# A change to a kernel

A Trainium2 kernel in raw Bass. Each change is traced through the code before it is run; then its result is given, and at the end why.

## The inputs

From the reference program:

~~~python
kernel_name = 'mk_adaln_d2_jaxref_r8_059e0f'
~~~

The reference program's inputs, by name, type and shape:

~~~text
L0_attn_x: float32 [1, 2048, 128]
L0_attn_norm_g: float32 [128]
L0_attn_norm_b: float32 [128]
L0_attn_qw: float32 [128, 128]
L0_attn_kw: float32 [128, 128]
L0_attn_vw: float32 [128, 128]
L0_attn_ow: float32 [128, 128]
L0_attn_ob: float32 [128]
L0_attn_ffn_norm_g: float32 [128]
L0_attn_ffn_norm_b: float32 [128]
L0_attn_w1: float32 [256, 128]
L0_attn_b1: float32 [256]
L0_attn_w2: float32 [128, 256]
L0_attn_b2: float32 [128]
L0_ffn_w_router: float32 [128, 8]
L0_ffn_w1: float32 [8, 128, 512]
L0_ffn_b1: float32 [8, 512]
L0_ffn_w2: float32 [8, 512, 128]
L0_ffn_b2: float32 [8, 128]
L0_c: float32 [1, 128]
L0_wmod: float32 [128, 768]
L1_attn_W_in: float32 [512, 128]
L1_attn_conv_w: float32 [256, 1, 4]
L1_attn_conv_b: float32 [256]
L1_attn_A_log: float32 [256, 16]
L1_attn_W_dt: float32 [256, 64]
L1_attn_b_dt: float32 [256]
L1_attn_W_B: float32 [16, 128]
L1_attn_W_C: float32 [16, 128]
L1_attn_W_out: float32 [128, 256]
L1_ffn_w_freq_real: float32 [128, 128]
L1_ffn_w_freq_imag: float32 [128, 128]
L1_ffn_bias: float32 [128]
L1_c: float32 [1, 128]
L1_wmod: float32 [128, 768]
~~~

## The kernel

This version passes the check below. Parts that the changes do not touch are left out, as marked.

~~~python
from contextlib import ExitStack
import numpy as np
import concourse.bass as bass
from concourse import mybir
ALU = mybir.AluOpType
ACT = mybir.ActivationFunctionType
AX = mybir.AxisListType
F32 = mybir.dt.float32
F32R = mybir.dt.float32r
BF16 = mybir.dt.bfloat16
P = 128
T = 2048
D = 128
TC = 512
NC = T // TC
NJ = TC // P
HEADS = 16
DH = D // HEADS
E = 8
HID = 512
NK = HID // P
NG = 6
NS = 16
DI = 256
ND = DI // P
# ... lines 26 to 29 left out
NR = DH // 2
# ... lines 31 to 33 left out
WIDTHS = [512, 512, 512, 512]
NL = len(WIDTHS)
ALONE = (NL * E - AHEAD) // 2 * 2
TOT = (ALONE + NP - 1) // NP * NP
COLS = ["norm_g", "norm_b", "ob", "ffn_g", "ffn_b", "b1_0", "b1_1", "b2", "conv_b0", "conv_b1",
        "b_dt0", "b_dt1", "c0", "c1", "gamma"]
COL = {n: i for i, n in enumerate(COLS)}
def build(nc, a, out):
    ctx = ExitStack()
    with ctx:
# ... lines 44 to 49 left out
        cols = sb("cols", [P, len(COLS)])
        ident = sb("ident", [P, P])
# ... lines 52 to 64 left out
        a_neg = sb("a_neg", [P, ND, NS])
        w_fft = sb("w_fft", [P, P])
        bias_row = sb("bias_row", [P, P])
        mods = sb("mods", [P, 8])
        gates = sb("gates", [P, 4, P])
# ... lines 70 to 76 left out
        wts = sb("wts", [P, NL, P])
# ... lines 78 to 81 left out
        ones = sbe("ones", [P, 8])
        group_avg = sbe("group_avg", [P, P])
        dft = sbe("dft", [P, 3, P])
# ... lines 85 to 88 left out
        w_o = sbe("w_o", [P, P])
        w_f1 = sbe("w_f1", [P, 2, P])
        w_f2 = sbe("w_f2", [P, 2, P])
        w_freq = sbe("w_freq", [P, 2, P])
        g_freq = sbe("g_freq", [P, 2, P])
        silu_c = sbe("silu_c", [P, 2])
        silu_cb = sbe("silu_cb", [P, 2, P])
# ... lines 96 to 112 left out
        nrm = sbe("nrm", [P, 2 * NJ])
        rnm = sbe("rnm", [P, 2 * NJ])
        x3T = sbe("x3T", [P, 2, TC])
        S = sbe("S", [P, DH, TC])
        q2 = sbe("q2", [P, 2, TC])
        rb = sbe("rb", [P, 4, TC])
        w_mod = S[:, 0:3, :].rearrange("p a b -> p (a b)").rearrange("p (l n) -> p l n", l=2)
        Qsb = sbe("Qsb", [P, 4, TC])
        ln0_x = Qsb[:, :, :].rearrange("p a (j d) -> p (a j) d", d=D)
        ZA = sbe("ZA", [P, 2, TC])
# ... lines 123 to 154 left out
        pO, pY0, pY1, pB = (ps(n) for n in ("pO", "pY0", "pY1", "pB"))
        pH01 = ctx.enter_context(nc.psum_tensor("pH01", [P, 2, TC], F32))
        pH0, pH1 = pH = [pH01[:, 0, :], pH01[:, 1, :]]
        pCT = ctx.enter_context(nc.psum_tensor("pCT", [P, 2, TC], F32))
        pC, pQ = pCT[:, 0, :], pCT[:, 1, :]
        pY = [pY0, pY1]
        PS = pH + pY
        pT = pH1
# ... lines 163 to 178 left out
        def tail_bank(c):
            return [(stage_bank(p, at)) for p, stages in later_stages() for at, stage, q, *_ in stages
                    if stage == "project" and q == c][0]
        def totals(p):
            return p + 1 - TOT
        def summed(c):
            return NP * (c + 1) <= TOT
        def sums(p):
# ... lines 187 to 198 stand in the diff
            mam_st mam_cd mam_bB mam_ub mam_dA mam_sc mam_z mam_zs  mam_y mam_y2 mam_o mam_x
            fft_o fft_b fft_x vec_chain act_chain pool_chain out_done""".split()
        s = {n: sem(n) for n in names}
# ... lines 202 to 208 stand in the diff
            def inner(p):
                c, k = divmod(p, NP)
                tail, front = c - 1, c + 1
                plan = []
                if 0 <= tail:
                    plan += [(1, "mid", "gate", tail), (2, "A", "project", tail), (2, "end", "tail_x", tail),
# ... lines 215 to 226 left out
                return [stage for when, *stage in plan if when == k]
# ... lines 228 to 231 left out
            last = NL - 1
            for stage in (("A", "total", NL * NP - 1), ("end", "gate", last), ("A", "project", last), ("end", "tail_x", last),
                          ("end", "bias", last), ("mid", "ln_last", last), ("A", "fill", 4),
                          ("A", "ln_turn", last, 2), ("A", "fill", 1), ("A", "fft", last)):
                yield (NL * NP, [stage])
        turns = [(0, 0)] + [(k[0], c) for _, stages in later_stages() for at, stage, c, *k in stages if stage == "ln_turn"]
# ... lines 238 to 249 stand in the diff
            sp.dma_start(w_f2[:, :, :], a["w_f2"]).then_inc(s["ld_ffn"], 16)
            sp.dma_start(w_router[:, :], a["w_router"]).then_inc(s["ld_moe"], 16)
            sp.dma_start(w_e1[:, :, :], a["w_e1"]).then_inc(s["ld_moe"], 16)
            sp.dma_start(w_e2[:, :, :], a["w_e2"]).then_inc(s["ld_moe"], 16)
            sp.dma_start(b_e1[:, :], a["b_e1"]).then_inc(s["ld_moe"], 16)
            sp.dma_start(b_e2[:, :, :], a["b_e2"]).then_inc(s["ld_moe"], 16)
            for n, t in (("w_in", w_in), ("w_dt", w_dt), ("w_bc", w_bc), ("w_out", w_out), ("a_log", a_neg),
                         ("w_freq", w_freq), ("conv_row", w_cx), ("part_row", part_row), ("later", later), ("dft", dft)):
                src = a[n].to_broadcast([P, ND, TAPS, P]) if n == "conv_row" else a[n]
                sp.dma_start(t[:], src).then_inc(s["ld_mam"], 16)
            ov = out.rearrange("(b p) d -> p b d", p=P)
            def store(c):
                sp.wait_ge(s["fft_x"], c + 1)
                sp.dma_start(rows_of(ov, c), outb[:, 0:blocks(c), :]).then_inc(s["out_done"], 16)
            for c in range(NL):
                w = WIDTHS[c]
                sp.wait_ge(s["mam_bcs"], c + 1)
                sp.dma_start(c_rows[c][:, 0:w], BCf[NS:2 * NS, c % 2, 0:w]).then_inc(s["mam_cd"], 16)
                sp.wait_ge(s["mam_cd"], 16 * (c + 1))
                for k in range(NP):
                    p = NP * c + k
                    if p >= NCB:
                        sp.wait_ge(s["mam_z"], 2 * (p - NCB + 1))
                    rows = c_rows[c:c + 1, 2 * k:2 * k + 2, 0:w].to_broadcast([P, 2, w])
                    q = p % NCB
                    sp.dma_start(Crow[:, 2 * q:2 * q + 2, 0:w], rows).then_inc(mam_c[q], 16)
# ... lines 276 to 278 left out
            sp.wait_ge(s["out_done"], 16 * NL)
        @block.gpsimd
        def _(pool):
            chain = [0]
            def link(ins):
                ins.then_inc(s["pool_chain"], 1)
                chain[0] += 1
                pool.wait_ge(s["pool_chain"], chain[0])
# ... lines 287 to 306 left out
            def output(p, o):
                m, w = 2 * p + o, WIDTHS[p // NP]
                c, k = divmod(p, NP)
                part = slice(2 * o, 2 * o + 2)
# ... lines 311 to 324 left out
                pool.tensor_tensor(Z, Hs[:, 2 * o:2 * o + 2, 0:w],
                                   Crow[:, 2 * (p % NCB) + o:2 * (p % NCB) + o + 1, 0:w].to_broadcast([P, ND, w]),
                                   ALU.mult).then_inc(s["mam_z"], 1)
                done["mam_z"] = m + 1
            def add_up(p):
# ... lines 330 to 336 left out
                pool.dma_start(Acc[:, c % 2, :, 0:w], [Zev, ZS][p % 2][:, :, 0:w], accum_op=ALU.add).then_inc(mam_s[p % 2], 16)
            link(pool.memset(mhalf[:, :], -0.5))
            pool.memset(ones[:, :], 1.0).then_inc(s["set_pool"], 1)
            for c in range(NC):
                jj = slice(c * NJ, (c + 1) * NJ)
                pool.wait_ge(s["ln_stats"], c + 1)
                link(pool.tensor_scalar(ln0_ve[:, jj], ln0_mv[:, jj, 1], EPS, None, ALU.add))
# ... lines 344 to 346 left out
            def expert_weights(q):
                if q == 0:
                    pool.wait_ge(s["ld_moe"], 16 * NMO)
                    pool.wait_ge(s["set_dve"], 3)
                gb = gates[:, 1:2, :]
                part = slice(E * NK // NC * q, E * NK // NC * (q + 1))
                pool.tensor_tensor(w_e2[:, part, :], w_e2[:, part, :], gb.to_broadcast([P, E * NK // NC, P]),
                                   ALU.mult).then_inc(s["set_pool"], 1)
                part = slice(E // NC * q, E // NC * (q + 1))
                pool.wait_ge(s["w_hi"], q + 1)
                pool.tensor_tensor(w_e1l[:, part, :], w_e1[:, part, :], w_e1h[:, part, :].bitcast(F32),
                                   ALU.subtract).then_inc(s["set_pool"], 1)
                if q == 0:
                    pool.tensor_tensor(b_e2[:, :, :], b_e2[:, :, :], gb.to_broadcast([P, NJ, P]),
                                       ALU.mult).then_inc(s["set_pool"], 1)
            pool.wait_ge(s["ld_mam"], 16 * NMA)
            pool.tensor_copy(sel[:, :], part_row[:, :]).then_inc(s["set_pool"], 1)
            for d in range(ND):
                pool.tensor_tensor(w_cx[:, d, :, :], w_cx[:, d, :, :], w_in[:, d:d + 1, :].to_broadcast([P, TAPS, P]),
                                   ALU.mult).then_inc(s["conv_w"], 1)
# ... lines 367 to 372 stand in the diff
                        pool.wait_ge(s["att_zs"], R)
                    pool.tensor_tensor(ZA[:, :, :], Qsb[:, 2 * (R % 2):2 * (R % 2) + 2, :], S[:, 2 * r:2 * r + 2, :],
                                       ALU.mult).then_inc(s["att_zo"], 1)
                    pool.wait_ge(s["att_zo"], R + 1)
                    if R >= 2:
                        pool.wait_ge(s["att_ow"], R - 1)
                    pool.tensor_tensor(ZAs[:, R % 2, :], ZA[:, 0, :], ZA[:, 1, :], ALU.add).then_inc(s["att_zs"], 1)
# ... lines 380 to 385 left out
            pool.tensor_tensor(w_out[:, :, :], w_out[:, :, :], gates[:, 2:3, :].to_broadcast([P, ND, P]),
                               ALU.mult).then_inc(s["set_pool"], 1)
            ln(0)
            def bias(c):
# ... lines 390 to 393 left out
                pool.tensor_tensor(outb[:, 0:J, :], rows_of(X, c), bias_row[:, None, :].to_broadcast([P, J, D]),
                                   ALU.add).then_inc(s["fft_b"], 1)
# ... lines 396 to 402 left out
            def rows(c):
# ... lines 404 to 410 left out
                link(pool.tensor_copy(st, bc))
                link(pool.tensor_tensor(st[32:64, :], bc[32:64, :], st[32:64, :], ALU.subtract))
                link(pool.tensor_tensor(P1[64:96, 0:w], bc[64:96, :], st[64:96, :], ALU.subtract))
# ... lines 414 to 416 left out
            def gate(c):
# ... lines 418 to 424 left out
                pool.tensor_tensor(Acc[:, c % 2, 0:2, 0:w], Acc[:, c % 2, 0:2, 0:w], Acc[:, c % 2, 2:4, 0:w],
                                   ALU.add).then_inc(s["mam_zs"], 1)
                pool.wait_ge(s["mam_zs"], c + 1)
                done["mam_zs"] = c + 1
                for d in range(ND):
                    pool.tensor_tensor(y2[:, d, 0:w], Acc[:, c % 2, d, 0:w], half_of(gz, c)[:, d, :],
                                       ALU.mult).then_inc(s["mam_y2"], 1)
# ... lines 432 to 445 left out
        def _(vec):
            chain = [0]
            L = [0]
            def link(ins):
                ins.then_inc(s["vec_chain"], 1)
                chain[0] += 1
                vec.wait_ge(s["vec_chain"], chain[0])
# ... lines 453 to 455 left out
            def ln_stats(c):
# ... lines 457 to 461 left out
                link(ins)
# ... lines 463 to 465 left out
            def ln_last(c):
# ... lines 467 to 469 left out
                for j in range(blocks(c)):
                    ins = vec.tensor_scalar(ln_x[:, j, :], rows_of(X, c)[:, j, :], ln_mv[:, j, 0:1], ln_rs[:, j:j + 1],
                                            ALU.subtract, ALU.mult)
                ins.then_inc(s["ln_xn"], 1)
            def gn(g, gamma, beta):
                link(vec.bn_aggr(gn_mv[:, :], gn_st[:, :, :].rearrange("p c k -> p (c k)")))
                vec.tensor_copy(gn_me[:, 0:1], gn_mv[:, 0:1])
                vec.scalar_tensor_tensor(gn_me[:, 1:2], gn_mv[:, 0:1], gn_mv[:, 0:1], gn_mv[:, 1:2],
                                         ALU.mult, ALU.add).then_inc(s["gn_m"], 1)
                vec.wait_ge(s["gn_mm"], g + 1)
                link(vec.tensor_copy(gn_g[:, :], pO[:, 0:2]))
                link(vec.scalar_tensor_tensor(gn_ve[:, :], gn_g[:, 0:1], gn_g[:, 0:1], gn_g[:, 1:2],
                                              ALU.mult, ALU.subtract))
                vec.tensor_scalar(gn_ve[:, :], gn_ve[:, :], -1.0, EPS, ALU.mult, ALU.add).then_inc(s["gn_v"], 1)
                vec.wait_ge(s["gn_r"], g + 1)
                link(vec.tensor_tensor(gn_sb[:, 0:1], gn_rs[:, :], col(gamma), ALU.mult))
                link(vec.scalar_tensor_tensor(gn_sb[:, 1:2], gn_g[:, 0:1], gn_sb[:, 0:1], col(beta),
                                              ALU.mult, ALU.subtract))
                vec.tensor_scalar(gn_sb[:, 1:2], gn_sb[:, 1:2], -1.0, None, ALU.mult).then_inc(s["gn_ready"], 1)
            def ln0_stats(c):
                vec.wait_ge(ld_x[c], 16)
                for j in range(c * NJ, (c + 1) * NJ):
                    ins = vec.bn_stats(ln0_st[:, j, :], X[:, j, :])
                link(ins)
                for j in range(c * NJ, (c + 1) * NJ):
                    ins = vec.bn_aggr(ln0_mv[:, j, :], ln0_st[:, j, :])
                ins.then_inc(s["ln_stats"], 1)
            def modulation(l):
                vec.wait_ge(s["mod_mm"], 2 * l + 2)
                vec.tensor_copy(mods[:, 4 * l:4 * l + 4], [pT, pB][l][:, 0:4])
# ... lines 500 to 562 stand in the diff
                    if c:
                        vec.wait_ge(s["att_zo"], R - NR + 1)
                    for o in range(2):
                        i = 2 * r + o
                        vec.wait_ge(s["att_kb"], 2 * R + o + 1)
                        sig(vec.tensor_tensor(pH[o][:, :], pH[o][:, :], vp[:, :], ALU.mult), "att_u", 2 * R + o + 1)
# ... lines 569 to 589 stand in the diff
                sig(vec.tensor_tensor(Xc, Xc, j4([pB, pC][c % 2][:, :]), ALU.add), "ffn_x1", c + 1)
            for c in range(NC):
                vec.wait_ge(s["ffn_o"], c + 1)
                if c >= 2:
                    vec.wait_ge(s["ffn_tok"], c - 1)
                vec.scalar_tensor_tensor(x3T[:, c % 2, :], pY[c % 2][:, :], col("b2"), hT[:, c, :], ALU.add,
                                         ALU.add).then_inc(s["ffn_x3"], 1)
# ... lines 597 to 601 left out
            def route(c, b):
# ... lines 603 to 606 left out
                def over(v):
                    return v[:, :, None].to_broadcast([P, J, E])
                link(vec.tensor_reduce(mx, logits, AX.X, ALU.max))
                vec.tensor_tensor(lg[:, 0:J, :], logits, over(mx), ALU.subtract).then_inc(s["moe_lg"], 1)
                vec.wait_ge(s["moe_ex"], c + 1)
                link(vec.tensor_reduce(sm, ex[:, 0:J, :], AX.X, ALU.add))
                link(vec.reciprocal(rs, sm))
                link(vec.tensor_tensor(pr[:, 0:J, :], ex[:, 0:J, :], over(rs), ALU.mult))
                full = [P, J, E, E]
                G, M = cmp_[:, 0, 0:J, :, :], cmp_[:, 1, 0:J, :, :]
                link(vec.tensor_tensor(G, pr[:, 0:J, None, :].to_broadcast(full), pr[:, 0:J, :, None].to_broadcast(full), ALU.is_gt))
                link(vec.tensor_tensor(M, G, later[:, None, :, 0:E].to_broadcast(full), ALU.mult))
                link(vec.tensor_tensor(G, M, M.rearrange("p t i j -> p t j i"), ALU.subtract))
                link(vec.tensor_reduce(rank[:, 0:J, :], G, AX.X, ALU.add))
                link(vec.tensor_tensor(rank[:, 0:J, :], rank[:, 0:J, :], later[:, None, :, E].to_broadcast([P, J, E]), ALU.is_lt))
                sig(vec.tensor_tensor(wts[:, c, 0:J * E].rearrange("p (t e) -> p t e", e=E), rank[:, 0:J, :], pr[:, 0:J, :],
                                      ALU.mult), "moe_w", c + 1)
            def weigh(c, b):
                vec.wait_ge(s["moe_bias"], c + 1)
                Xc = rows_of(X, c)
                sig(vec.tensor_tensor(Xc, Xc, tokens(PS[b], c), ALU.add), "moe_xb", c + 1)
            def moe_acc(g):
                c, e = divmod(g, E)
                vec.wait_ge(s["moe_g2"], NK * (g + 1))
                for j in range(blocks(c)):
                    Xj = rows_of(X, c)[:, j, :]
                    ins = vec.scalar_tensor_tensor(Xj, pO[:, j * P:(j + 1) * P], wts[:, c, j * E + e:j * E + e + 1], Xj,
# ... lines 634 to 640 left out
            def products(m):
# ... lines 642 to 644 left out
                vec.tensor_tensor(pU[:, :, 0:w], half_of(u, c), pB[:, None, 0:w].to_broadcast([P, ND, w]),
                                  ALU.mult).then_inc(s["mam_ub"], 1)
            def scans(m):
# ... lines 648 to 654 left out
                for d in range(ND):
                    vec.tensor_tensor_scan(Hs[:, 2 * o + d, 0:w], dA[:, 4 * (p % 2) + 2 * o + d, 0:w], pU[:, d, 0:w],
                                           HL[:, d, n:n + 1] if c else 0.0, ALU.mult, ALU.add).then_inc(s["mam_sc"], 1)
# ... lines 658 to 660 left out
            def gate(c):
# ... lines 662 to 664 left out
                for d in range(ND):
                    vec.tensor_tensor(y2[:, d, 0:WIDTHS[c]], pY[d][:, 0:WIDTHS[c]], half_of(gz, c)[:, d, :], ALU.mult).then_inc(s["mam_y2"], 1)
            def tail_x(c):
                vec.wait_ge(s["mam_o"], c + 1)
                Xc = rows_of(X, c)
                sig(vec.tensor_tensor(Xc, Xc, tokens(PS[tail_bank(c)], c), ALU.add), "mam_x", c + 1)
            def fft(c, b):
# ... lines 672 to 674 left out
                sig(vec.tensor_tensor(ob, tokens(PS[b], c), ob, ALU.add), "fft_x", c + 1)
            vec.memset(h3T[:, 0:HALO], 0.0).then_inc(s["mam_hist"], 1)
            def run(p, stages, last):
                for at, stage, c, *k in stages:
# ... lines 679 to 681 left out
                    if stage in ("ln_stats", "ln_last", "step", "gate", "tail_x"):
                        {"ln_stats": ln_stats, "ln_last": ln_last, "step": step, "gate": gate, "tail_x": tail_x}[stage](c)
                    elif stage in ("route", "weigh", "fft"):
                        {"route": route, "weigh": weigh, "fft": fft}[stage](c, b)
# ... lines 686 to 698 left out
        @block.scalar
        def _(act):
            chain = [0]
            L = [0]
            def link(ins):
# ... lines 704 to 714 stand in the diff
                w = WIDTHS[c]
                if high is not None:
                    act.wait_ge(s["h2_lo"], c)
                    act.wait_ge(s["moe_rt"], c)
                    nc.scalar.activation(high, PS[b][:, 0:w], ACT.Identity, bias=mods[:, m:m + 1],
# ... lines 720 to 723 left out
            act.wait_ge(s["set_dve"], 1)
# ... lines 725 to 728 left out
            L[0] = NC
            def xn_of(k, c):
                act.wait_ge(s["gn_ready"], k + 1)
                if c >= 2:
                    act.wait_ge(s["att_qkv" if k == 0 else "ffn_h"], (3 if k == 0 else 2) * (c - 1))
# ... lines 734 to 759 stand in the diff
                    act.wait_ge(s["att_qb"], R + 1)
# ... lines 761 to 768 stand in the diff
                    act.wait_ge(s["ld_moe"], 16 * NMO)
                part = slice(E // NC * c, E // NC * (c + 1))
                nc.scalar.copy(w_e1h[:, part, :], w_e1[:, part, :]).then_inc(s["w_hi"], 1)
            act.wait_ge(s["ld_mam"], 16 * NMA)
            nc.scalar.activation(a_neg[:, :, :], a_neg[:, :, :], ACT.Exp).then_inc(s["exp_A"], 1)
            act.wait_ge(s["set_dve"], 3)
            xn_of(1, 0)
            for c in range(NC):
                if c + 1 < NC:
                    xn_of(1, c + 1)
                for m in range(2):
# ... lines 780 to 782 left out
                    nc.scalar.activation(h1[:, 2 * (c % 2) + m, :], pH[m][:, :], ACT.Silu,
# ... lines 784 to 789 left out
            def turn(c, b):
                act.wait_ge(s["moe_wt"], c + 1)
                nc.scalar.copy(wT[:, :], PS[b][:, P:2 * P]).then_inc(s["moe_wts"], 1)
            def x_part(c, d, b):
# ... lines 794 to 798 left out
                if d and c + 1 < NL:
                    nc.scalar.copy(h3T[:, 0:HALO], h3T[:, w:w + HALO]).then_inc(s["mam_hist"], 1)
            def rows(c, b):
# ... lines 802 to 805 left out
                nc.scalar.copy(BCf[:, c % 2, 0:w], PS[b][0:96, 0:w]).then_inc(s["mam_bcs"], 1)
# ... lines 807 to 825 left out
            def decays(p):
# ... lines 827 to 831 left out
                for r in range(4):
                    n = 2 * k + r // 2
                    nc.scalar.activation(dA[:, 4 * (p % 2) + r, 0:WIDTHS[c]], half_of(dt, c)[:, r % 2, :], ACT.Exp,
                                         scale=a_neg[:, r % 2, n:n + 1]).then_inc(s["mam_dA"], 1)
            def turned(c, which, b):
                ln([h2T, h4T, h4T][which][:, 0:WIDTHS[c]], c, 2 + 2 * which, b, None if which else h2h[:, c, 0:WIDTHS[c]])
            def run(p, stages, places):
                for at, stage, c, *k in stages:
                    if at not in places:
                        continue
                    if stage in ("ln_turn", "route", "turn", "x_part", "rows", "dt_part", "z_part"):
                        {"ln_turn": turned, "route": route, "turn": turn, "x_part": x_part, "rows": rows, "dt_part": dt_part,
                         "z_part": z_part}[stage](c, *k, stage_bank(p, at))
# ... lines 845 to 855 left out
        def _(pe):
            mm = nc.tensor.matmul
# ... lines 858 to 863 left out
            def ln(c, b):
                use(b, "ln_evac", L[0] + 1)
                pe.wait_ge(s["ln_xn"], L[0] + 1)
                for j in range(blocks(c)):
                    ins = nc.tensor.transpose(PS[b][:, j * P:(j + 1) * P], ln_x[:, j, :], ident[:, :])
                ins.then_inc(s["ln_tr"], 1)
                L[0] += 1
# ... lines 871 to 879 stand in the diff
                    mm([pT, pB][l][:, i:i + 1], wm(k), silu_c[:, l:l + 1], start=True, stop=True)
# ... lines 881 to 889 stand in the diff
                for j in range(NJ):
                    ins = nc.tensor.transpose(pCT[:, c % 2, j * P:(j + 1) * P], ln0_x[:, c * NJ + j, :], ident[:, :])
                ins.then_inc(s["ln_tr"], 1)
            L[0] = NC
            def warm(bank, n):
# ... lines 895 to 932 stand in the diff
            def out_part(R):
# ... lines 934 to 939 stand in the diff
                if R >= NR * NC:
# ... lines 941 to 978 stand in the diff
            def ffn_tok(c):
                pe.wait_ge(s["ffn_x3"], c + 1)
                if c >= 2:
                    pe.wait_ge(s["ffn_x1"], c - 1)
                for j in range(NJ):
                    ins = mm([pB, pC][c % 2][:, j * P:(j + 1) * P], x3T[:, c % 2, j * P:(j + 1) * P], diag_ga[:, :],
                             start=True, stop=True)
                ins.then_inc(s["ffn_tok"], 1)
            for c in range(NC):
                pe.wait_ge(s["xn_ready"], NC + c + 1)
# ... lines 989 to 999 stand in the diff
                        pe.wait_ge(s["ffn_x3"], c - 1)
                    ins = mm(pY[c % 2][:, :], w_f2[:, m, :], h1[:, 2 * (c % 2) + m, :], start=(m == 0), stop=(m == 1))
                ins.then_inc(s["ffn_o"], 1)
            ln(0, 1)
            ffn_tok(NC - 1)
            def route(c, b):
                pe.wait_ge(s["ln_evac"], E0[c])
                if c == 0:
                    pe.wait_ge(s["ld_moe"], 16 * NMO)
                h = h2T[:, :]
                use(b, "moe_lg", c + 1)
                for j in range(blocks(c)):
                    ins = mm(PS[b][:, j * E:(j + 1) * E], h[:, j * P:(j + 1) * P], w_router[:, :], start=True, stop=True)
                ins.then_inc(s["moe_rt"], 1)
            def turn(c, b):
                pe.wait_ge(s["moe_w"], c + 1)
                use(b, "moe_wts", c + 1)
                nc.tensor.transpose(PS[b][:, P:2 * P], wts[:, c, :], ident[:, :]).then_inc(s["moe_wt"], 1)
            def weigh(c, b):
                pe.wait_ge(s["moe_wts"], c + 1)
                use(b, "moe_xb", c + 1)
                for j in range(blocks(c)):
                    ins = mm(PS[b][:, j * P:(j + 1) * P], wT[:, :], b_e2[:, j, :], start=True, stop=True)
                ins.then_inc(s["moe_bias"], 1)
            def up(g, k):
                n = NK * g + k
                use(n % 2, "moe_g", n + 1)
                c, part, w = g // E, slice(k * P, (k + 1) * P), WIDTHS[g // E]
# ... lines 1028 to 1031 left out
                mm(pH[n % 2][:, 0:w], w_e1h[:, g % E, part], h2h[:, c, 0:w], start=True, stop=False)
                mm(pH[n % 2][:, 0:w], w_e1h[:, g % E, part], h2l[:, c, 0:w], start=False, stop=False)
                mm(pH[n % 2][:, 0:w], w_e1l[:, g % E, part], h2h[:, c, 0:w], start=False, stop=True).then_inc(s["moe_h"], 1)
# ... lines 1035 to 1084 left out
            def x_part(c, d, b):
# ... lines 1086 to 1091 left out
                for k in range(TAPS):
                    ins = mm(PS[b][:, 0:w], w_cx[:, d, k, :], h3T[:, k:k + w], start=(k == 0), stop=(k == TAPS - 1))
                ins.then_inc(s["mam_xp"], 1)
            def rows(c, b):
                pe.wait_ge(s["ln_evac"], E1[c])
                use(b, "mam_bcs", c + 1)
                mm(PS[b][0:96, 0:WIDTHS[c]], w_bc[:, :], h4T[:, 0:WIDTHS[c]], start=True, stop=True).then_inc(s["mam_bc"], 1)
            def dt_part(c, d, b):
                pe.wait_ge(s["ln_evac"], E1[c])
                use(b, "mam_dt", 2 * c + d + 1)
                mm(PS[b][:, 0:WIDTHS[c]], w_dt[:, d, :], h4T[:, 0:WIDTHS[c]], start=True, stop=True).then_inc(s["mam_dtp"], 1)
            def z_part(c, d, b):
                use(b, "mam_gz", 2 * c + d + 1)
                mm(PS[b][:, 0:WIDTHS[c]], w_in[:, ND + d, :], h4T[:, 0:WIDTHS[c]], start=True, stop=True).then_inc(s["mam_zp"], 1)
            def row_b(m):
# ... lines 1107 to 1109 left out
                    pe.wait_ge(s["mam_st"], c + 1)
                if m:
                    pe.wait_ge(s["mam_ub"], m)
                mm(pB[:, 0:w], sel[:, n:n + 1].to_broadcast([96, P]), ST[:, c % 2, 0:w], start=True, stop=True).then_inc(s["mam_bB"], 1)
            def total(p, o):
                if not 0 <= p < NL * NP or not alone(p):
# ... lines 1116 to 1122 stand in the diff
                    use(3, "mam_y", 1)
                Z = [Zev, ZS][p % 2]
                pe.wait_ge(s["mam_z"], 2 * p + o + 1)
                for d in range(ND):
                    ins = mm(pY[d][:, 0:w], ident[:, :], Z[:, 2 * o + d, 0:w], start=(k == 0 and o == 0),
                             stop=(k == NP - 1 and o == 1))
                if o:
                    ins.then_inc(s["mam_y"], 1)
            def fill(n):
                pe.wait_ge(s[held[2][0]], held[2][1])
                warm(pY0, n)
# ... lines 1134 to 1136 left out
            def project(c, b):
# ... lines 1138 to 1141 left out
                for j in range(blocks(c)):
                    for d in range(ND):
                        ins = mm(PS[b][:, j * P:(j + 1) * P], y2[:, d, j * P:(j + 1) * P], w_out[:, d, :],
                                 start=(d == 0), stop=(d == 1))
                ins.then_inc(s["mam_o"], 1)
            def fft(c, b):
                use(b, "fft_x", c + 1)
                pe.wait_ge(s["ln_evac"], E2[c])
                for j in range(blocks(c)):
                    ins = mm(PS[b][:, j * P:(j + 1) * P], h4T[:, j * P:(j + 1) * P], w_fft[:, :], start=True, stop=True)
# ... lines 1152 to 1155 left out
            def run(p, stages, places):
                for at, stage, *k in stages:
                    if at in places and stage in mine:
                        mine[stage](*k, stage_bank(p, at))
            for p, stages in later_stages():
                pair(p, stages)
def constants():
    n = np.arange(D)
    turn = 2 * np.pi * (np.outer(n, n) % D) / D
    dft = np.stack([np.cos(turn), np.sin(turn), -np.sin(turn)], 1).astype(np.float32)
# ... lines 1166 to 1173 left out
def kernel(**inputs):
# ... lines 1175 to 1183 left out
    cols = {
# ... lines 1185 to 1222 left out
~~~

## The check

Each version is built for the chip and then run in the instruction-level simulator with its race detector on. The run must end, and the outputs must be finite and agree with the reference within bounds. A version can fail by a data race, a semaphore race, a deadlock, NaN or inf, wrong values, a read of memory that it has not written, or a refusal by the build. The simulator fills memory that was never written with NaN and refuses most reads of bytes that still belong to an earlier tile. The race detector takes semaphore waits and drains, with what follows from them, as order. Queue order serves between TensorE's matmuls and transposes, except in the row-tile case below; on another engine it does not order a compute instruction's write after an earlier compute instruction's read, whatever the distance. It also counts as data races, when nothing orders them, two engines on one PSUM bank and 32-partition quadrant, reads included; two matmuls from different row tiles of one tiling mode into one bank and quadrant; and two Pool instructions in which different Q7 cores both read or both write the same 16 partitions, the cores being counted from each operand's start partition. A wait on an engine's compute instruction covers its earlier compute instructions. Most reads of SBUF or PSUM bytes last written under another tensor's name are refused, padding included.

## Change 1, to the kernel above

~~~diff
--- before.py
+++ after.py
@@ -187,12 +187,12 @@
             return len([q for q in range(min(p + 1, TOT)) if q % 2 == p % 2 and q % NP])
         def col(n):
             return cols[:, COL[n]:COL[n] + 1]
-        names = """ld_small ld_attn ld_ffn ld_moe ld_mam
+        names = """ld_cols ld_ident ld_mod0 ld_mod1 ld_small ld_attn ld_ffn ld_moe ld_mam
             silu_c_ready mod_mm set_cb set_dve set_pool w_hi h2_hi h2_lo fr_mm fr_sb fft_mm fft_w exp_A neg_A
             ln_stats ln_rstd ln_xn ln_tr ln_evac conv_w
             gn_m gn_mm gn_v gn_r gn_ready xn_ready
             att_pick att_qkv att_sq att_hi att_lo att_ss att_nr att_r att_rb att_rbs att_vp
-            att_kb att_qb att_qs att_u att_sc att_zo att_zs att_ow att_x2
+            att_kb att_qb att_qs att_u att_sc att_zo att_zs att_zl att_ow att_x2
             ffn_h ffn_silu ffn_o ffn_x3 ffn_tok ffn_x1
             moe_rt moe_lg moe_ex moe_w moe_wt moe_wts moe_bias moe_xb moe_h moe_g moe_g2 moe_acc
             mam_hist mam_xp mam_zp mam_gz mam_dtp mam_bc mam_bcs mam_xc mam_dt mam_u
@@ -202,7 +202,7 @@
         ld_x = [sem(f"ld_x{c}") for c in range(NC)]
         mam_c = [sem(f"mam_c{i}") for i in range(NCB)]
         mam_s = [sem(f"mam_s{i}") for i in range(2)]
-        NSM, NAT, NFF, NMO, NMA = 6, 2, 2, 5, 10
+        NSM, NAT, NFF, NMO, NMA = 2, 2, 2, 5, 10
         c_rows = nc.dram_tensor("c_rows", (NL, NS, TC), F32).ap()
         block = ctx.enter_context(nc.Block())
         def later_stages():
@@ -238,12 +238,12 @@
         E0, E1, E2 = ({c: NC + i + 1 for i, (which, c) in enumerate(turns) if which == n} for n in range(3))
         @block.sync
         def _(sp):
-            sp.dma_start(cols[:, :], a["cols"]).then_inc(s["ld_small"], 16)
+            sp.dma_start(cols[:, :], a["cols"]).then_inc(s["ld_cols"], 16)
             xv = a["x"].rearrange("(c j p) d -> c p j d", c=NC, j=NJ)
             for c in range(NC):
                 sp.dma_start(X[:, c * NJ:(c + 1) * NJ, :], xv[c]).then_inc(ld_x[c], 16)
                 if c == 0:
-                    sp.dma_start(ident[:, :], a["ident"]).then_inc(s["ld_small"], 16)
+                    sp.dma_start(ident[:, :], a["ident"]).then_inc(s["ld_ident"], 16)
             sp.dma_start(w_qkv[:, :, :], a["w_qkv"]).then_inc(s["ld_attn"], 16)
             sp.dma_start(w_o[:, :], a["w_o"]).then_inc(s["ld_attn"], 16)
             sp.dma_start(w_f1[:, :, :], a["w_f1"]).then_inc(s["ld_ffn"], 16)
@@ -367,6 +367,8 @@
             for c in range(NC):
                 for r in range(NR):
                     R = NR * c + r
+                    if R == NR * NC - 1:
+                        break
                     pool.wait_ge(s["att_qs"], R + 1)
                     pool.wait_ge(s["att_sc"], 2 * R + 2)
                     if R:
@@ -500,63 +502,72 @@
                 link(vec.tensor_copy(gates[:, 2 * l:2 * l + 2, :], [pO, pY0][l][:, 0:256].rearrange("p (g d) -> p g d", g=2)))
                 mc = mods[:, 4 * l:4 * l + 4].rearrange("p (a b) -> p a b", b=2)[:, :, 1]
                 vec.tensor_scalar(mc, mc, 1.0, None, ALU.add).then_inc(s["set_dve"], 1)
-            def clamp_gates():
+            def gate_sizes():
                 link(vec.tensor_scalar(gate_t[:, :, :], gates[:, :, :], 0.0, 2.0, ALU.is_ge, ALU.mult))
                 link(vec.scalar_tensor_tensor(gates[:, :, :], gates[:, :, :], -1.0, gates[:, :, :], ALU.mult, ALU.max))
                 link(vec.tensor_scalar(gates[:, :, :], gates[:, :, :], 0.25, None, ALU.max))
+            def gate_signs():
                 link(vec.scalar_tensor_tensor(gates[:, :, :], gate_t[:, :, :], -1.0, gates[:, :, :], ALU.add, ALU.mult))
                 vec.tensor_tensor(diag_ga[:, :], ident[:, :], gates[:, 0, :], ALU.mult)
                 vec.tensor_tensor(bias_row[:, :], bias_row[:, :], gates[:, 3, :], ALU.mult).then_inc(s["set_dve"], 1)
-            ln0_stats(0)
-            vec.wait_ge(s["silu_c_ready"], 1)
-            vec.tensor_copy(silu_cb[:, 0, :], silu_c[:, 0:1].to_broadcast([P, P])).then_inc(s["set_cb"], 1)
-            vec.tensor_copy(silu_cb[:, 1, :], silu_c[:, 1:2].to_broadcast([P, P])).then_inc(s["set_cb"], 1)
-            for c in range(1, NC):
-                ln0_stats(c)
-            modulation(0)
-            for c in range(NC):
+            def ln0_apply(c):
                 vec.wait_ge(s["ln_rstd"], c + 1)
                 vec.wait_ge(s["ln_stats"], c + 1)
                 for j in range(c * NJ, (c + 1) * NJ):
                     ins = vec.tensor_scalar(ln0_x[:, j, :], X[:, j, :], ln0_mv[:, j, 0:1], ln0_rs[:, j:j + 1],
                                             ALU.subtract, ALU.mult)
                 ins.then_inc(s["ln_xn"], 1)
+            vec.wait_ge(s["silu_c_ready"], 1)
+            vec.tensor_copy(silu_cb[:, 0, :], silu_c[:, 0:1].to_broadcast([P, P])).then_inc(s["set_cb"], 1)
+            vec.tensor_copy(silu_cb[:, 1, :], silu_c[:, 1:2].to_broadcast([P, P])).then_inc(s["set_cb"], 1)
+            ln0_stats(0)
+            ln0_apply(0)
+            ln0_stats(1)
+            modulation(0)
+            ln0_stats(2)
+            ln0_stats(3)
+            for c in range(1, NC):
+                ln0_apply(c)
             L[0] = NC
-            modulation(1)
             for c in range(NC):
                 vec.wait_ge(s["ln_evac"], c + 1)
                 ins = vec.bn_stats(gn_st[:, c, :], hT[:, c, :])
             link(ins)
             gn(0, "norm_g", "norm_b")
+            modulation(1)
             def qk_parts(c):
-                for k in range(2):
-                    vec.wait_ge(s["att_hi"], 2 * c + k + 1)
-                    vec.wait_ge(s["att_sq"], 2 * c + k + 1)
+                for i, k in enumerate((1, 0)):
+                    vec.wait_ge(s["att_hi"], 2 * c + i + 1)
+                    vec.wait_ge(s["att_sq"], 2 * c + i + 1)
                     vec.tensor_tensor(qk_lo[:, 2 * (c % 2) + k, :], pY[k][:, :], qk_hi[:, 2 * (c % 2) + k, :].bitcast(F32),
                                       ALU.subtract).then_inc(s["att_lo"], 1)
-            def norms(c):
-                vec.wait_ge(s["att_nr"], c + 1)
-                link(vec.tensor_scalar(nrm[:, :], nrm[:, :], 1e-12, None, ALU.max))
-                vec.reciprocal(rnm[:, :], nrm[:, :]).then_inc(s["att_r"], 1)
+            def norms(c, i=None):
+                part = slice(0, 2 * NJ) if i is None else slice(NJ * i, NJ * i + NJ)
+                vec.wait_ge(s["att_nr"], 2 * c + (2 if i is None else i + 1))
+                n = nrm[:, part]
+                link(vec.scalar_tensor_tensor(n, n, 1e-12, n, ALU.max, ALU.max))
+                vec.reciprocal(rnm[:, part], n).then_inc(s["att_r"], 1)
             def values(c):
                 vec.wait_ge(s["att_qkv"], 3 * c + 3)
-                vec.wait_ge(s["att_rbs"], 2 * c + 2)
+                vec.wait_ge(s["att_rbs"], 2 * c + 1)
                 sig(vec.tensor_tensor(vp[:, :], pB[:, :], rb[:, 2 * (c % 2) + 1, :], ALU.mult), "att_vp", c + 1)
             def finish(c):
                 vec.wait_ge(s["att_ow"], NR * (c + 1))
+                vec.wait_ge(s["att_rbs"], 2 * c + 2)
                 link(vec.scalar_tensor_tensor(pO[:, :], pO[:, :], float(1.0 / np.sqrt(DH)), rb[:, 2 * (c % 2), :],
                                               ALU.mult, ALU.mult))
                 sig(vec.scalar_tensor_tensor(hT[:, c, :], pO[:, :], col("ob"), hT[:, c, :], ALU.add, ALU.add),
                     "att_x2", c + 1)
                 link(vec.bn_stats(gn_st[:, c, :], hT[:, c, :]))
-            vec.memset(wts[:, :, :], 0.0)
             vec.tensor_copy(pick[:, :, :].rearrange("p i (h v) -> p i h v", v=DH),
                             ident[:, :].rearrange("p (h i) -> p i h", i=DH)[:, :, :, None].to_broadcast([P, DH, HEADS, DH])
                             ).then_inc(s["att_pick"], 1)
+            gate_sizes()
             qk_parts(0)
-            clamp_gates()
-            norms(0)
+            norms(0, 0)
+            gate_signs()
             values(0)
+            norms(0, 1)
             for c in range(NC):
                 for r in range(NR):
                     R = NR * c + r
@@ -569,21 +580,28 @@
                         sig(vec.tensor_tensor_scan(S[:, i, :], col("gamma").to_broadcast([P, TC]), pH[o][:, :],
                                                    S[:, i, TC - 1:TC] if c else 0.0, ALU.mult, ALU.add),
                             "att_sc", 2 * R + o + 1)
+                        if r == 1 and o == 0 and c + 1 < NC:
+                            qk_parts(c + 1)
                         if r == 2 and o == 0 and c:
                             finish(c - 1)
-                    if c + 1 < NC and r < NR - 1:
-                        [qk_parts, norms, lambda c: None][r](c + 1)
+                        if r == 3 and o == 0 and c + 1 < NC:
+                            norms(c + 1)
                 if c + 1 < NC:
                     values(c + 1)
-            vec.wait_ge(s["fr_mm"], 2)
-            vec.tensor_copy(g_freq[:, 0, :], pH0[:, 0:P]).then_inc(s["fr_sb"], 1)
-            vec.tensor_copy(g_freq[:, 1, :], pH1[:, 0:P]).then_inc(s["fr_sb"], 1)
+            vec.wait_ge(s["att_qs"], NR * NC)
+            vec.wait_ge(s["att_zs"], NR * NC - 1)
+            vec.tensor_tensor(ZA[:, :, :], Qsb[:, 2:4, :], S[:, DH - 2:DH, :], ALU.mult).then_inc(s["att_zl"], 1)
             finish(NC - 1)
             gn(1, "ffn_g", "ffn_b")
+            vec.wait_ge(s["fr_mm"], 2)
+            vec.tensor_copy(g_freq[:, 0, :], pQ[:, 0:P]).then_inc(s["fr_sb"], 1)
+            vec.tensor_copy(g_freq[:, 1, :], pQ[:, P:2 * P]).then_inc(s["fr_sb"], 1)
+            vec.wait_ge(s["exp_A"], 1)
+            vec.scalar_tensor_tensor(a_neg[:, :, :], a_neg[:, :, :], -2.0, a_neg[:, :, :], ALU.mult,
+                                     ALU.add).then_inc(s["neg_A"], 1)
+            vec.memset(wts[:, :, :], 0.0)
             vec.wait_ge(s["fft_mm"], 1)
-            vec.scalar_tensor_tensor(w_fft[:, :], pH0[:, 0:P], 1.0 / D, gates[:, 3, :], ALU.mult, ALU.mult).then_inc(s["fft_w"], 1)
-            vec.wait_ge(s["exp_A"], 1)
-            vec.tensor_scalar(a_neg[:, :, :], a_neg[:, :, :], -1.0, None, ALU.mult).then_inc(s["neg_A"], 1)
+            vec.scalar_tensor_tensor(w_fft[:, :], pQ[:, 2 * P:3 * P], 1.0 / D, gates[:, 3, :], ALU.mult, ALU.mult).then_inc(s["fft_w"], 1)
             def ffn_x1(c):
                 vec.wait_ge(s["ffn_tok"], c + 1)
                 Xc = X[:, c * NJ:(c + 1) * NJ, :]
@@ -704,11 +722,11 @@
                 ins.then_inc(s["act_chain"], 1)
                 chain[0] += 1
                 act.wait_ge(s["act_chain"], chain[0])
-            act.dma_start(w_mod[:, 0, :], a["w_mod0"]).then_inc(s["ld_small"], 16)
+            act.dma_start(w_mod[:, 0, :], a["w_mod0"]).then_inc(s["ld_mod0"], 16)
             act.dma_start(group_avg[:, :], a["group_avg"]).then_inc(s["ld_small"], 16)
             act.dma_start(bias_row[:, :], a["fft_bias"].to_broadcast([P, P])).then_inc(s["ld_small"], 16)
-            act.dma_start(w_mod[:, 1, :], a["w_mod1"]).then_inc(s["ld_small"], 16)
-            act.wait_ge(s["ld_small"], 16 * NSM)
+            act.dma_start(w_mod[:, 1, :], a["w_mod1"]).then_inc(s["ld_mod1"], 16)
+            act.wait_ge(s["ld_cols"], 16)
             nc.scalar.activation(silu_c[:, :], cols[:, COL["c0"]:COL["c0"] + 2], ACT.Silu).then_inc(s["silu_c_ready"], 1)
             def ln(dest, c, m, b, high=None):
                 act.wait_ge(s["ln_tr"], L[0] + 1)
@@ -734,26 +752,28 @@
                 nc.scalar.activation(xn[:, c % 2, :], hT[:, c, :], ACT.Identity, bias=gn_sb[:, 1:2],
                                      scale=gn_sb[:, 0:1]).then_inc(s["xn_ready"], 1)
             def qk_parts(c):
-                for k in range(2):
-                    act.wait_ge(s["att_qkv"], 3 * c + k + 1)
+                for i, k in enumerate((1, 0)):
+                    act.wait_ge(s["att_qkv"], 3 * c + i + 1)
                     if c >= 2:
                         act.wait_ge(s["att_qb"], NR * (c - 1))
                     nc.scalar.copy(qk_hi[:, 2 * (c % 2) + k, :], pY[k][:, :]).then_inc(s["att_hi"], 1)
                     nc.scalar.activation(q2[:, k, :], pY[k][:, :], ACT.Square).then_inc(s["att_sq"], 1)
-            def norms(c):
-                act.wait_ge(s["att_ss"], c + 1)
-                nc.scalar.activation(nrm[:, :], pY1[:, 0:2 * NJ], ACT.Sqrt).then_inc(s["att_nr"], 1)
-            def spread(c):
-                for k in range(2):
-                    act.wait_ge(s["att_rb"], 2 * c + k + 1)
-                    if c >= 2:
-                        act.wait_ge(s["att_x2"], c - 1)
-                    nc.scalar.copy(rb[:, 2 * (c % 2) + k, :], pY[k][:, :]).then_inc(s["att_rbs"], 1)
+            def norms(c, i):
+                act.wait_ge(s["att_ss"], 2 * c + i + 1)
+                nc.scalar.activation(nrm[:, NJ * i:NJ * i + NJ], pY[1 - i][:, 0:NJ], ACT.Sqrt).then_inc(s["att_nr"], 1)
+            def spread(c, i):
+                act.wait_ge(s["att_rb"], 2 * c + i + 1)
+                if c >= 2:
+                    act.wait_ge(s["att_x2"], c - 1)
+                nc.scalar.copy(rb[:, 2 * (c % 2) + 1 - i, :], pY[1 - i][:, :]).then_inc(s["att_rbs"], 1)
+            act.wait_ge(s["ld_small"], 16 * NSM)
+            nc.scalar.activation(nrm[:, 0:1], group_avg[:, 0:1], ACT.Sqrt)
             xn_of(0, 0)
             qk_parts(0)
+            norms(0, 0)
+            spread(0, 0)
+            norms(0, 1)
             xn_of(0, 1)
-            norms(0)
-            spread(0)
             for c in range(NC):
                 for r in range(NR):
                     R = NR * c + r
@@ -761,8 +781,13 @@
                     if R >= 2:
                         act.wait_ge(s["att_zo"], R - 1)
                     nc.scalar.copy(Qsb[:, 2 * (R % 2):2 * (R % 2) + 2, :], pCT[:, :, :]).then_inc(s["att_qs"], 1)
-                    if c + 1 < NC and r < NR - 1:
-                        [qk_parts, norms, spread][r](c + 1)
+                    if R == 0:
+                        spread(0, 1)
+                    if c + 1 < NC and r == 0:
+                        qk_parts(c + 1)
+                    if c + 1 < NC and r >= 2:
+                        [norms, spread][r - 2](c + 1, 0)
+                        [norms, spread][r - 2](c + 1, 1)
                 if c + 2 < NC:
                     xn_of(0, c + 2)
                 if c == 0:
@@ -871,9 +896,9 @@
             def gn(g):
                 pe.wait_ge(s["gn_m"], g + 1)
                 mm(pO[:, 0:2], group_avg[:, :], gn_me[:, :], start=True, stop=True).then_inc(s["gn_mm"], 1)
-            pe.wait_ge(s["ld_small"], 16 * NSM)
-            pe.wait_ge(s["set_cb"], 2)
-            for l in range(2):
+            def modulation(l):
+                pe.wait_ge(s[["ld_mod0", "ld_mod1"][l]], 16)
+                pe.wait_ge(s["set_cb"], 2)
                 def wm(k):
                     return w_mod[:, l, k * P:(k + 1) * P]
                 for i, k in enumerate((0, 1, 3, 4)):
@@ -881,9 +906,11 @@
                 for i, k in enumerate((2, 5)):
                     ins = mm([pO, pY0][l][:, i * P:(i + 1) * P], silu_cb[:, l, :], wm(k), start=True, stop=True)
                     ins.then_inc(s["mod_mm"], 1)
+            modulation(0)
+            pe.wait_ge(s["ld_ident"], 16)
             for c in range(NC):
                 if c == 1:
-                    pe.wait_ge(s["set_dve"], 1)
+                    modulation(1)
                 if c >= 2:
                     pe.wait_ge(s["ln_evac"], c - 1)
                 pe.wait_ge(s["ln_xn"], c + 1)
@@ -895,38 +922,36 @@
                 for _ in range(n):
                     mm(bank[:, :], ident[:, :], X[:, 0:NJ, :], start=True, stop=True)
             warm(pH0, 2)
-            pe.wait_ge(s["set_dve"], 2)
+            pe.wait_ge(s["ld_small"], 16 * NSM)
+            pe.wait_ge(s["set_dve"], 1)
             gn(0)
             warm(pH0, 3)
             pe.wait_ge(s["ld_attn"], 16 * NAT)
             pe.wait_ge(s["set_pool"], 1)
-            pe.wait_ge(s["att_pick"], 1)
+            pe.wait_ge(s["set_dve"], 2)
             def qkv(c):
                 pe.wait_ge(s["xn_ready"], c + 1)
                 if c:
                     pe.wait_ge(s["att_rbs"], 2 * c)
-                for k in range(2):
+                for k in (1, 0):
                     mm(pY[k][:, :], w_qkv[:, k, :], xn[:, c % 2, :], start=True, stop=True).then_inc(s["att_qkv"], 1)
             def v_part(c):
                 if c:
                     pe.wait_ge(s["att_vp"], c)
                 mm(pB[:, :], w_qkv[:, 2, :], xn[:, c % 2, :], start=True, stop=True).then_inc(s["att_qkv"], 1)
-            def norms(c):
-                v_part(c)
-                pe.wait_ge(s["att_sq"], 2 * c + 2)
-                pe.wait_ge(s["att_lo"], 2 * c + 2)
-                for k in range(2):
-                    for j in range(NJ):
-                        ins = mm(pY1[:, k * NJ + j:k * NJ + j + 1], q2[:, k, j * P:(j + 1) * P], ones[:, 0:1],
-                                 start=True, stop=True)
+            def norms(c, i):
+                k = 1 - i
+                pe.wait_ge(s["att_sq"], 2 * c + i + 1)
+                pe.wait_ge(s["att_lo"], 2 * c + i + 1)
+                for j in range(NJ):
+                    ins = mm(pY[k][:, j:j + 1], q2[:, k, j * P:(j + 1) * P], ones[:, 0:1], start=True, stop=True)
                 ins.then_inc(s["att_ss"], 1)
-            def spread(c):
-                pe.wait_ge(s["att_r"], c + 1)
-                for k in range(2):
-                    for j in range(NJ):
-                        r = rnm[:, k * NJ + j:k * NJ + j + 1].to_broadcast([P, P])
-                        ins = mm(pY[k][:, j * P:(j + 1) * P], r, ident[:, :], start=True, stop=True)
-                    ins.then_inc(s["att_rb"], 1)
+            def spread(c, i):
+                pe.wait_ge(s["att_r"], c + 2 if c else i + 1)
+                for j in range(NJ):
+                    r = rnm[:, i * NJ + j:i * NJ + j + 1].to_broadcast([P, P])
+                    ins = mm(pY[1 - i][:, j * P:(j + 1) * P], r, ident[:, :], start=True, stop=True)
+                ins.then_inc(s["att_rb"], 1)
             def replicate(bank, c, k, i):
                 mm(bank, pick[:, i, :], qk_hi[:, 2 * (c % 2) + k, :], start=True, stop=False)
                 return mm(bank, pick[:, i, :], qk_lo[:, 2 * (c % 2) + k, :], start=False, stop=True)
@@ -934,6 +959,11 @@
                 c, r = divmod(R, NR)
                 if r == 0 and c:
                     pe.wait_ge(s["att_x2"], c)
+                if R == NR * NC - 1:
+                    pe.wait_ge(s["att_zl"], 1)
+                    mm(pO[:, :], w_o[:, :], ZA[:, 0, :], start=False, stop=False)
+                    mm(pO[:, :], w_o[:, :], ZA[:, 1, :], start=False, stop=True).then_inc(s["att_ow"], 1)
+                    return
                 pe.wait_ge(s["att_zs"], R + 1)
                 mm(pO[:, :], w_o[:, :], ZAs[:, R % 2, :], start=(r == 0), stop=(r == NR - 1)).then_inc(s["att_ow"], 1)
             def k_row(R, o):
@@ -941,38 +971,48 @@
                     return
                 c, r = divmod(R, NR)
                 if r == 0:
-                    pe.wait_ge(s["att_lo"], 2 * c + 2)
+                    pe.wait_ge(s["att_lo"], 2 * c + 1)
                 if R:
                     pe.wait_ge(s["att_sc"], 2 * R + o - 1)
                 replicate(pH[o], c, 1, 2 * r + o).then_inc(s["att_kb"], 1)
-            for stage in (qkv, norms, spread):
-                stage(0)
+            qkv(0)
+            v_part(0)
+            norms(0, 0)
+            pe.wait_ge(s["att_pick"], 1)
             k_row(0, 0)
+            spread(0, 0)
             k_row(0, 1)
+            norms(0, 1)
             for c in range(NC):
                 for r in range(NR):
                     R = NR * c + r
                     if R:
                         pe.wait_ge(s["att_qs"], R)
+                    if r == 0:
+                        pe.wait_ge(s["att_lo"], 2 * c + 2)
                     replicate(pC, c, 0, 2 * r)
                     replicate(pQ, c, 0, 2 * r + 1).then_inc(s["att_qb"], 1)
+                    if R == 0:
+                        spread(0, 1)
                     k_row(R + 1, 0)
-                    if c + 1 < NC and r < NR - 1:
-                        [qkv, norms, spread][r](c + 1)
+                    if c + 1 < NC and r == 0:
+                        qkv(c + 1)
+                    if c + 1 < NC and r == 2:
+                        v_part(c + 1)
+                    if c + 1 < NC and r >= 2:
+                        [norms, spread][r - 2](c + 1, 0)
+                        [norms, spread][r - 2](c + 1, 1)
                     k_row(R + 1, 1)
                     if R >= 2:
                         out_part(R - 2)
+            out_part(NR * NC - 2)
             pe.wait_ge(s["ld_mam"], 16 * NMA)
-            pe.wait_ge(s["att_sc"], 2 * NR * NC)
+            out_part(NR * NC - 1)
+            pe.wait_ge(s["att_qs"], NR * NC)
             for k in range(2):
-                mm(pH[k][:, 0:P], w_freq[:, k, :], dft[:, 0, :], start=True, stop=False)
-                mm(pH[k][:, 0:P], w_freq[:, 1 - k, :], dft[:, 1 + k, :], start=False, stop=True).then_inc(s["fr_mm"], 1)
-            out_part(NR * NC - 2)
-            pe.wait_ge(s["fr_sb"], 2)
-            mm(pH0[:, 0:P], g_freq[:, 0, :], dft[:, 0, :], start=True, stop=False)
-            mm(pH0[:, 0:P], g_freq[:, 1, :], dft[:, 2, :], start=False, stop=True).then_inc(s["fft_mm"], 1)
-            out_part(NR * NC - 1)
-            warm(pB, 3)
+                mm(pQ[:, k * P:k * P + P], w_freq[:, k, :], dft[:, 0, :], start=True, stop=False)
+                mm(pQ[:, k * P:k * P + P], w_freq[:, 1 - k, :], dft[:, 1 + k, :], start=False, stop=True).then_inc(s["fr_mm"], 1)
+            warm(pB, 2)
             gn(1)
             warm(pB, 3)
             pe.wait_ge(s["ld_ffn"], 16 * NFF)
@@ -989,11 +1029,13 @@
                 for m in range(2):
                     if c:
                         pe.wait_ge(s["ffn_silu"], 2 * c + m - 1)
-                    elif m == 0:
-                        pe.wait_ge(s["fft_w"], 1)
                     mm(pH[m][:, :], w_f1[:, m, :], xn[:, c % 2, :], start=True, stop=True).then_inc(s["ffn_h"], 1)
                 if c:
                     ffn_tok(c - 1)
+                else:
+                    pe.wait_ge(s["fr_sb"], 2)
+                    mm(pQ[:, 2 * P:3 * P], g_freq[:, 0, :], dft[:, 0, :], start=True, stop=False)
+                    mm(pQ[:, 2 * P:3 * P], g_freq[:, 1, :], dft[:, 2, :], start=False, stop=True).then_inc(s["fft_mm"], 1)
                 for m in range(2):
                     pe.wait_ge(s["ffn_silu"], 2 * c + m + 1)
                     if m == 0 and c >= 2:
@@ -1116,7 +1158,7 @@
                     return
                 c, k = divmod(p, NP)
                 w = WIDTHS[c]
-                if k == 0 and o == 0 and c:
+                if k == 0 and o == 0 and c and not summed(c - 1):
                     pe.wait_ge(s["mam_y2"], 2 * c)
                 if p == TOT and o == 0:
                     use(2, "mam_y", 1)
~~~

### Trace

1. Hunks in order.
- Names: adds `ld_cols`, `ld_ident`, `ld_mod0`, `ld_mod1`, `att_zl`; `NSM` goes 6 to 2.
- SP and ACT loads: one semaphore each for cols, ident, w_mod halves.
- Pool: `break` at R = 15.
- Vector: `clamp_gates` split, `ln0_apply`, modulation(1) after gn(0), key-before-query order, norms in halves, last ZA product, frequency work moved to pQ, `wts` memset moved, a_neg negation rewritten.
- ACT: norms/spread by half, a dummy Sqrt into `nrm[:, 0:1]`.
- PE: `modulation(l)`, halves, the two-matmul last `out_part`, frequency matmuls in pQ, the `fft_w` wait removed.
- `total`: the `mam_y2` wait made conditional.

2. Load counts. `ld_small` now carries only group_avg and bias_row, 32 = 16 * NSM. cols: ACT waits `ld_cols` 16, and Vector follows through `silu_c_ready`. ident: PE waits `ld_ident` before the transposes; Vector first reads it for `pick`, after `ln_evac`. bias_row: Vector reads it in `gate_signs`, after `gn_mm` 1, which PE issues behind `ld_small` 32. w_mod halves each have a PE wait. Every first read has its load behind it.

3. Does the start deadlock? Vector first does silu_cb, then stats(0), then apply(0), which waits for `ln_rstd` 1 from Pool after `ln_stats` 1. PE modulation(0) needs `set_cb` 2, already given. PE at c = 1 runs modulation(1) without the former `set_dve` 1 wait. l = 0 writes pT (pH1) and pO; l = 1 writes pB and pY0: no bank is shared with Vector's read of l = 0. gn(0) overwrites pO behind `set_dve` 1. qkv(0) overwrites pY0 behind `set_dve` 2, which Vector gives after gn(0), and gn(0) itself asks only for 1. No cycle.

4. S overlays w_mod: the first scan follows Vector's `mod_mm` 4. Qsb overlays ln0_x: ACT has waited all `ln_tr`. Both close.

5. Dummy Sqrt. It reads group_avg after ld_small 32 and writes nrm[:, 0:1] with no increment. Is norms(0,0)'s later write to nrm[:, 0:4] ordered after it? That waits `att_ss` 1, which PE gives after `att_sq` 1, an ACT instruction behind the dummy. Ordered.

6. First chunk, semaphore by semaphore.
- qkv gives att_qkv 1 (k = 1, pY1) and 2 (k = 0, pY0); v_part gives 3. ACT and Vector loop `enumerate((1, 0))` in the same order, so att_hi/sq/lo 1 mean keys.
- PE norms(0,0) waits sq 1, lo 1, overwrites pY1[:, 0:4]; ACT reads it and gives att_nr 1; Vector gives att_r 1; PE spread(0,0) writes pY1 behind att_r 1; ACT gives att_rbs 1, writing rb[:, 1]; values(0) reads rb[:, 1] on att_rbs 1.
- PE norms(0,1) comes after spread(0,0), as ACT's norms(0,1) comes after its spread(0,0). Vector norms(0,1) waits att_nr 2, gives att_r 2. PE spread(0,1) waits that at R = 0; ACT copies Qsb first, on att_qb 1, then spread(0,1). qkv(1) waits att_rbs 2. The chain advances.

7. Middle trip, c = 1 preparing chunk 2. r = 0: PE qkv(2) waits rbs 4; ACT qk_parts(2) waits att_qb 4, freeing qk_hi slot 0. Vector qk_parts(2) runs after scan (r 1, o 0). r = 2: v_part(2) waits att_vp 2; norms wait sq/lo 5 and 6; ACT gives att_nr 5, 6. r = 3: Vector norms(2) waits 6, gives att_r 4 (2 + 1 + 1); PE waits c + 2 = 4. ACT spread(2) waits att_x2 1.
At r = 2, Vector's finish(0) needs att_ow 4, from out_part(3), issued at R = 5; PE out_part(4) needs att_x2 1, later in the same r = 2 trip. No cycle.

8. Could a half be overwritten too early? nrm for chunk 2 is written after att_ss 5, behind PE spread(1), behind att_r 3, so Vector has read it. rnm is rewritten after att_nr 6, which follows PE's spread(1) reads. Reuse of pY waits for both rbs halves. q2 is rewritten after ACT has waited the earlier att_ss. xn slot reuse waits att_qkv 3(c-1), so the delayed v_part is included. finish gained `att_rbs` 2c + 2 for rb's query half. Order holds in each.

9. New operand check: `scalar_tensor_tensor(n, n, 1e-12, n, max, max)` gives max(n, 1e-12), all in SBUF on the same partitions; the -2a + a form gives -a. Both values match the old ones.

10. Last R = 15. Pool stops after R = 14: att_zo and att_zs reach 15. Visible waits ask at most att_zo 14 (ACT, R = 15) and 12 (Vector), att_zs 15. Vector waits att_qs 16 and att_zs 15, so ZA is free; Qsb slot 15 % 2 = 1 is 2:4, S rows 6:8 match. The scans before it are signalled through `sig`; its body is left out, but scans reading the product just written rest on the same call.
PE adds ZA[:, 0] and ZA[:, 1] with start False onto pO, which is the sum ZAs would have given; att_ow reaches 16 and finish(3) proceeds. w_o and ZA are declared with the same default type. Lines 380 to 385 are left out, so whether the break skips anything there cannot be read.

11. pQ. PE writes it after att_qs 16, ACT's last read of pCT. Two groups in one bank run one after the other, each completed; the Trainium skill's PSUM page says `first_mm` clears bits, not data, so columns 0:P survive. The third group, columns 2P:3P, waits fr_sb 2, after both Vector reads. Vector reaches fr_sb after gn(1), which PE serves before the FFN, so no cycle. Then exp_A: ACT gives it before xn_of(1,0). ffn_tok(1) uses pC, another bank.

12. The removed `fft_w` wait guarded pH0. FFN's first write to pH0/pH1 now follows att_zl 1, after the last scans. Does PE's fft read w_fft unordered? It follows ln_evac E2, downstream of ln_stats on Vector (of ln_last for the last chunk), after w_fft in queue; a later wait covers it.

13. wts memset, now before the w_fft op: the first route comes after ffn_x1, where Vector's own signals cover it, and PE's turn reads after moe_w. Initialised in time.

14. `total`: with chunk c-1 summed, Vector's gate never reads pY for it (Pool gate uses Acc). A chunk starting above TOT has c-1 unsummed, keeping the wait; one starting at p == TOT takes `use(2)` and `use(3)`. The helpers' bodies are partly left out, yet the skipped wait guards only an access that is absent.

15. Weighing: no printed line leaves a conflict, short count or cycle. The riskiest new access is Vector's write of ZA on R = 15, closed by `vec.wait_ge(s["att_zs"], NR * NC - 1)` and by PE's `att_zl` wait. The residual risk lies in the hidden Pool lines after the break. The forecast is that the version will pass.

Verdict before the run: it passes the check (chance of passing: 80 in 100).

### Result

The version passed the check. It also gave the right result on a Trainium2 chip.

## Why change 1 passed

A near version failed with a data race:

~~~text
PsumBankConflict: PSUM bank conflict (core 0): DVE READ(pY1) and the earlier Activation READ(pY1) both use PSUM bank 2, partitions 0-31, and nothing orders them: the earlier instruction is Activation instruction #13 and engine DVE is only synchronized with Activation instructions through #12.
Prior Instruction I-2250 : ACT Activation out=[dt.float32@q2_set+512:[[1024, 128], [1, 512]]] in=[dt.float32@pY1_set:[[512, 128], [1, 512]], 0, 1, 0] func=ActivationFunctionType.Square  update:S[att_sq]++1
[cut]
~~~

From that version to this one:

~~~diff
--- before.py
+++ after.py
@@ -539,4 +539,5 @@
                 for i, k in enumerate((1, 0)):
                     vec.wait_ge(s["att_hi"], 2 * c + i + 1)
+                    vec.wait_ge(s["att_sq"], 2 * c + i + 1)
                     vec.tensor_tensor(qk_lo[:, 2 * (c % 2) + k, :], pY[k][:, :], qk_hi[:, 2 * (c % 2) + k, :].bitcast(F32),
                                       ALU.subtract).then_inc(s["att_lo"], 1)
~~~

The place where the near version broke is the query/key split, where two engines read one bank. ACT makes two reads of `pY[k]`: a copy that signals `att_hi`, then `ACT.Square` that signals `att_sq`. Vector then reads the same `pY[k]` for `qk_lo`. `att_hi` covers only the copy. Square is behind it in ACT's queue and may still be reading.

The line that orders it is `vec.wait_ge(s["att_sq"], 2 * c + i + 1)`. ACT and Vector both loop over `enumerate((1, 0))`, so for chunk 0 the value 1 means the key bank pY1 and 2 means pY0.

The near version differs only by lacking this line. Its message names a DVE read and the Activation Square read on pY1, with Vector synchronized through #12 while Square is #13. The output offset 512 in `q2` is k = 1. The DVE instruction is cut off; it is likely the `qk_lo` subtraction, and #12 likely the copy.

The deciding rule, that two engines on one bank and quadrant collide even when both read, comes from the stated check and the message. The PSUM page measures the same for ScalarE and VectorE reads on trn2. The earlier kernel held an equivalent `att_sq` wait, indexed by `k`. The near version on a chip: not run.

The trace in hindsight. The forecast was right. One count in step 10 is false: visible waits on `att_zo` ask for up to 15, not 14, because Pool's own `pool.wait_ge(s["att_zo"], R + 1)` asks for 15 at R = 14. Pool's 15 increments meet it, so the conclusion stands. Step 6 came closest: it found that `enumerate((1, 0))` runs alike on both engines, "so att_hi/sq/lo 1 mean keys", which makes the `att_sq` wait point at the right bank. It did not ask whether Vector's read could meet ACT's second read of that bank, and step 15 named the ZA write as riskiest instead, so the line that the near version lacks was never tested for what it prevents.

Step 10 left open whether the Pool `break` skips hidden work, and rested on the unseen body of `sig`; steps 12 and 14 leaned on partly hidden `ln_last` and helper bodies. The pass, and the right result on a chip, settle those doubts for this version.

To carry over. When one engine reads a PSUM bank twice and another engine then reads it, check that the wait names the last of those reads, in the order in which both engines loop. A wait on the first read leaves a read-against-read bank conflict.
